# A change to a kernel

A Trainium2 kernel in Tile for eight cores. Each change is traced through the code before it is run; then its result is given, and at the end why.

## The inputs

From the reference program:

~~~python
kernel_name = 'mk_conv_preact_d2_conv_nchw256_cce28f'
~~~

The reference program's inputs, by name, type and shape, before any split over the cores:

~~~text
x: bfloat16 [4, 256, 128, 128]
L0_conv_w_conv: bfloat16 [9, 256]
L0_conv_gamma: bfloat16 [9]
L0_conv_beta: bfloat16 [9]
L1_conv_g_norm: bfloat16 [256]
L1_conv_b_norm: bfloat16 [256]
L1_conv_g_norm1: bfloat16 [64]
L1_conv_b_norm1: bfloat16 [64]
L1_conv_W_in: bfloat16 [256, 64]
L1_conv_W_conv: bfloat16 [128, 1, 4]
L1_conv_b_conv: bfloat16 [128]
L1_conv_W_xproj: bfloat16 [36, 128]
L1_conv_W_dt: bfloat16 [128, 4]
L1_conv_b_dt: bfloat16 [128]
L1_conv_A_log: bfloat16 [128, 16]
L1_conv_D_par: bfloat16 [128]
L1_conv_W_outp: bfloat16 [64, 128]
L1_conv_skip_scale: bfloat16 [1]
L1_conv_W_fc1: bfloat16 [256, 64]
L1_conv_b_fc1: bfloat16 [256]
L1_conv_W_fc2: bfloat16 [64, 256]
L1_conv_b_fc2: bfloat16 [64]
L1_conv_W_out: bfloat16 [256, 256]
L1_conv_bn_g: bfloat16 [256]
L1_conv_bn_b: bfloat16 [256]
L1_conv_bn_mean: bfloat16 [256]
L1_conv_bn_var: bfloat16 [256]
~~~

## The kernel

This version passes the check below. Parts that the changes do not touch are left out, as marked.

~~~python
from contextlib import ExitStack
import concourse.bass as bass
import concourse.tile as tile
from concourse import mybir
from concourse.masks import make_identity
F32 = mybir.dt.float32
BF16 = mybir.dt.bfloat16
ACT = mybir.ActivationFunctionType
ALU = mybir.AluOpType
AX = mybir.AxisListType
L = 16384
# ... lines 12 to 20 stand in the diff
        "x": (("core_a", "core_b"), "hbm", None, None),
        "L0_conv_w_conv": (None, "hbm"),
        "L1_conv_g_norm": h,
        "L1_conv_b_norm": h,
        "L1_conv_W_out": ("hbm", None),
        "L1_conv_bn_g": h,
        "L1_conv_bn_b": h,
        "L1_conv_bn_mean": h,
        "L1_conv_bn_var": h,
    }
def kernel(tc, ins, outs):
    nc = tc.nc
    with ExitStack() as es:
        Body(tc, nc, ins, outs[0], es).run()
class Body:
    def __init__(self, tc, nc, ins, out, es):
        self.tc, self.nc, self.ins, self.out, self.es = tc, nc, ins, out, es
    def col(self, ap, n, name, dt=F32):
        nc = self.nc
        raw = self.wk.tile([n, 1], BF16, name=name + "_r")
        nc.sync.dma_start(out=raw[:], in_=ap.unsqueeze(1))
        t = self.cp.tile([n, 1], dt, name=name)
        nc.vector.tensor_copy(t[:], raw[:])
        return t
    def transpose(self, src, m, n, dst):
        nc = self.nc
        ps = self.ps.tile([128, 128], BF16, name="tps", tag="tps")
        nc.tensor.transpose(ps[:n, :m], src, self.ident[:m, :m])
        nc.vector.tensor_copy(dst, ps[:n, :m])
    def rstd(self, out, var):
        nc = self.nc
        nc.vector.tensor_scalar(out, var, 0.0, EPS, ALU.max, ALU.add)
        nc.scalar.activation(out, out, ACT.Sqrt)
        nc.vector.reciprocal(out, out)
    def run(self):
        tc, nc, es = self.tc, self.nc, self.es
        self.cp = es.enter_context(tc.tile_pool(name="const", bufs=1))
        self.dr = es.enter_context(tc.tile_pool(name="dr", bufs=1, space=bass.MemoryType.DRAM))
        self.pid = nc.sync.partition_id()
        self.pid_v = nc.vector.partition_id()
        with ExitStack() as s2:
            self.wk = s2.enter_context(tc.tile_pool(name="wk", bufs=1))
            self.ps = s2.enter_context(
                tc.tile_pool(name="ps", bufs=2, space=bass.MemoryType.PSUM)
            )
            self.load_x()
            self.masks()
            self.layer0()
            self.weights()
            self.gn2_ln()
        self.main()
    def load_x(self):
        nc = self.nc
        self.x = self.wk.tile([128, 128, 128], BF16, name="xraw")
        for i in range(8):
            nc.sync.dma_start(
                out=self.x[:, 16 * i : 16 * i + 16, :],
                in_=self.ins["x"][0, :, 16 * i : 16 * i + 16, :],
            )
    def masks(self):
        nc, cp, wk = self.nc, self.cp, self.wk
        idf = wk.tile([128, 128], F32, name="idf")
        make_identity(nc, idf[:])
        self.ident = cp.tile([128, 128], BF16, name="ident")
        nc.vector.tensor_copy(self.ident[:], idf[:])
        gm = wk.tile([128, 16], F32, name="gm")
        nc.vector.reduce_sum(gm[:], idf[:].rearrange("p (g d) -> p g d", g=16), axis=AX.X)
        self.g8 = wk.tile([128, 16, 8], F32, name="g8")
        nc.vector.tensor_scalar_mul(
            self.g8[:], gm[:].unsqueeze(2).to_broadcast([128, 16, 8]), 1.0 / 8.0
        )
        hm = wk.tile([128, 2], F32, name="hm")
        nc.vector.reduce_sum(hm[:], idf[:].rearrange("p (s d) -> p s d", s=2), axis=AX.X)
        self.b64 = cp.tile([128, 2, 64], BF16, name="b64")
        nc.vector.tensor_scalar_mul(
            self.b64[:], hm[:].unsqueeze(2).to_broadcast([128, 2, 64]), 1.0 / 64.0
        )
        self.one16 = cp.tile([16, 128], BF16, name="one16")
        nc.vector.memset(self.one16[:], 1.0)
        self.epsc = cp.tile([128, 1], F32, name="epsc")
# ... lines 101 to 103 left out
    def group_norm_coef(self, mean, ex2, name):
        nc, wk = self.nc, self.wk
        st = wk.tile([128, 2], F32, name=name + "_st")
        nc.vector.tensor_copy(st[:, 0:1], mean)
        nc.vector.tensor_copy(st[:, 1:2], ex2)
        ps = self.ps.tile([128, 2], F32, name=name + "_ps", tag="small")
        nc.tensor.matmul(
            ps[:], self.g8[:].rearrange("p a b -> p (a b)"), st[:], start=True, stop=True
# ... lines 112 to 123 left out
    def layer0(self):
# ... lines 125 to 129 left out
        for hb in range(16):
            rows = x[:, 8 * hb : 8 * hb + 8, :]
            nc.vector.tensor_reduce(
                pool16[:, hb, :],
                rows.rearrange("p hi (wb wi) -> p wb hi wi", wi=8),
                axis=AX.XY,
                op=ALU.add,
            )
            nc.scalar.activation(
                junk[:],
                rows.rearrange("p a b -> p (a b)"),
# ... lines 141 to 153 left out
        nc.vector.tensor_scalar(
            xp[:], pool16[:].rearrange("p a b -> p (a b)"), r64[:], t[:], ALU.mult, ALU.add
# ... lines 156 to 165 left out
        every = wk.tile([128, 8, 18], F32, name="sg_every")
        with tc.collective(
            replica_groups=[list(range(8))], shared_outs=[every[:]], sems=1
        ) as cc:
            inc = cc.remote_dma_broadcast_einops(
                every[:],
# ... lines 172 to 175 left out
            cc.wait_inc(cc.sems[0], inc, acquire=[every[:]])
# ... lines 177 to 181 left out
        for i in range(8):
            nc.scalar.activation(
# ... lines 184 to 186 left out
                bias=t[:],
                scale=r[:],
            )
        ev = every[:].rearrange("p (b h) f -> p b h f", h=2)
# ... lines 191 to 194 left out
        sq = wk.tile([128, 8, 9], F32, name="sigsq")
        nc.vector.tensor_mul(sq[:], sig[:], sig[:])
        st = wk.tile([128, 2, 9], F32, name="sigst")
        nc.vector.reduce_sum(st[:, 0, :], sig[:].rearrange("p b o -> p o b"), axis=AX.X)
        nc.vector.reduce_sum(st[:, 1, :], sq[:].rearrange("p b o -> p o b"), axis=AX.X)
        ps = self.ps.tile([128, 18], F32, name="sigps", tag="small")
        nc.tensor.matmul(
            ps[:], self.ones[:], st[:].rearrange("p a b -> p (a b)"), start=True, stop=True
# ... lines 203 to 208 left out
        rs = wk.tile([128, 9], F32, name="sigrs")
        self.rstd(rs[:], var[:])
        gb = wk.tile([128, 2, 9], BF16, name="sggb")
        nc.scalar.dma_start(
            out=gb[:, 0, :], in_=self.ins["L0_conv_gamma"][:].partition_broadcast(128)
        )
        nc.scalar.dma_start(
            out=gb[:, 1, :], in_=self.ins["L0_conv_beta"][:].partition_broadcast(128)
        )
        nc.vector.tensor_mul(rs[:], rs[:], gb[:, 0, :])
        sg = wk.tile([128, 9], F32, name="sg")
        nc.vector.tensor_copy(sg[:], sig[:, bass.ds(self.pid_v, 1), :].squeeze(1))
        nc.vector.tensor_sub(sg[:], sg[:], mv[:, 0, :])
        nc.vector.tensor_mul(sg[:], sg[:], rs[:])
        nc.vector.tensor_add(sg[:], sg[:], gb[:, 1, :])
        dg = wk.tile([128, 9, 128], BF16, name="dg")
        for k in range(9):
            nc.vector.tensor_scalar_mul(dg[:, k, :], self.ident[:], sg[:, k : k + 1])
        self.x1 = self.wk.tile([128, 2, L // 2], BF16, name="x1")
        self.x1d = self.dr.tile([128, 2, L // 2], BF16, name="x1d")
        self.bn = wk.tile([128, 64, 6], F32, name="bn2")
        for j in range(32):
# ... lines 231 to 240 left out
            xo = self.x1[:, :, 256 * j : 256 * j + 256]
# ... lines 242 to 246 left out
            for par in range(2):
                nc.vector.bn_stats(self.bn[:, 2 * j + par, :], xo[:, par, :])
            if j % 4 == 3:
                sl = slice(1024 * (j // 4), 1024 * (j // 4) + 1024)
                nc.sync.dma_start(out=self.x1d[:, :, sl], in_=self.x1[:, :, sl])
    def weights(self):
        nc, cp, wk, ins = self.nc, self.cp, self.wk, self.ins
        g = lambda k: ins["L1_conv_" + k][tuple(slice(None) for _ in ins["L1_conv_" + k].shape)]
# ... lines 255 to 265 left out
        tmp = wk.tile([128, 4, 128], BF16, name="taptmp")
        for j in range(4):
            nc.vector.tensor_scalar_mul(
                tmp[:, j, :], w2[:, 0, :, :].rearrange("p a b -> p (a b)"), wcf[:, j : j + 1]
            )
            self.transpose(tmp[:, j, :], 128, 128, self.tap[:, j, :])
        self.wz = cp.tile([128, 128], BF16, name="wz")
        self.transpose(w2[:, 1, :, :].rearrange("p a b -> p (a b)"), 128, 128, self.wz[:])
        self.b_conv = self.col(g("b_conv"), 128, "b_conv")
        self.b_dt = self.col(g("b_dt"), 128, "b_dt")
# ... lines 276 to 279 left out
        self.wbc = cp.tile([128, 32], BF16, name="wbc")
        nc.vector.tensor_copy(self.wbc[:], wxT[:, 4:36])
# ... lines 282 to 285 left out
        ps = self.ps.tile([128, 128], F32, name="wps", tag="small")
        nc.tensor.matmul(ps[:], wx[0:4, :], wdT[:], start=True, stop=True)
        self.wdt = cp.tile([128, 128], BF16, name="wdt")
        nc.vector.tensor_copy(self.wdt[:], ps[:])
        al = wk.tile([128, 16], BF16, name="al")
        nc.scalar.dma_start(out=al[:], in_=g("A_log")[:, :])
        self.A = cp.tile([128, 16], F32, name="A")
        nc.scalar.activation(self.A[:], al[:], ACT.Exp)
        nc.vector.tensor_scalar_mul(self.A[:], self.A[:], -1.0)
        dp = self.col(g("D_par"), 128, "D_par")
        self.dD = cp.tile([128, 128], BF16, name="dD")
        nc.vector.tensor_scalar_mul(self.dD[:], self.ident[:], dp[:])
# ... lines 298 to 304 left out
        self.wop = cp.tile([128, 2, 128], BF16, name="wop")
        nc.vector.memset(self.wop[:], 0.0)
        for s in range(2):
            nc.vector.tensor_scalar(
                self.wop[:, s, 64 * s : 64 * s + 64], woT[:], mo[:], None, ALU.subtract
# ... lines 310 to 314 left out
        for dup in range(2):
            nc.scalar.dma_start(
                out=gb1[64 * dup : 64 * dup + 64, 0:1], in_=g("g_norm1")[:].unsqueeze(1)
            )
            nc.scalar.dma_start(
                out=gb1[64 * dup : 64 * dup + 64, 1:2], in_=g("b_norm1")[:].unsqueeze(1)
            )
            for hh in range(2):
                nc.scalar.dma_start(
                    out=f1[:, hh, dup, :], in_=g("W_fc1")[128 * hh : 128 * hh + 128, :]
# ... lines 325 to 328 left out
        for hh in range(2):
            self.transpose(
                f1[:, hh, :, :].rearrange("p a b -> p (a b)"), 128, 128, fc1r[:, hh, :]
            )
            nc.vector.tensor_scalar_mul(self.fc1[:, hh, :], fc1r[:, hh, :], g1[:])
            b = self.col(g("b_fc1")[128 * hh : 128 * hh + 128], 128, "b_fc1_%d" % hh)
            ps = self.ps.tile([128, 1], F32, name="wps", tag="small")
            nc.tensor.matmul(ps[:], fc1r[0:64, hh, :], gb1[0:64, 1:2], start=True, stop=True)
            nc.vector.tensor_add(b[:], b[:], ps[:])
            self.b_fc1.append(b)
# ... lines 339 to 342 left out
        for hh in range(2):
            for s in range(2):
                self.transpose(
                    f2[:, 128 * hh : 128 * hh + 128],
                    64,
                    128,
                    self.fc2[:, s, hh, 64 * s : 64 * s + 64],
                )
        skr = wk.tile([128, 1], BF16, name="skr")
        nc.scalar.dma_start(out=skr[:], in_=g("skip_scale")[:].partition_broadcast(128))
# ... lines 353 to 355 left out
        nc.vector.tensor_scalar_mul(self.dskip[:], self.ident[:], skf[:])
        w = wk.tile([128, 256], BF16, name="wout")
# ... lines 358 to 360 left out
        self.wout = cp.tile([128, 2, 128], BF16, name="woutT")
        for hh in range(2):
            self.transpose(
                wp[:, 2 * hh : 2 * hh + 2, :].rearrange("p a b -> p (a b)"),
                128,
                128,
                self.wout[:, hh, :],
            )
        b2 = wk.tile([128, 1], BF16, name="b2")
        for dup in range(2):
            nc.scalar.dma_start(out=b2[64 * dup : 64 * dup + 64, :], in_=g("b_fc2")[:].unsqueeze(1))
        ps = self.ps.tile([128, 1], F32, name="wps", tag="small")
        for hh in range(2):
            nc.tensor.matmul(ps[:], self.wout[:, hh, :], b2[:], start=hh == 0, stop=hh == 1)
        bg, bb = self.col(g("bn_g"), 128, "bn_g"), self.col(g("bn_b"), 128, "bn_b")
        bm, bv = self.col(g("bn_mean"), 128, "bn_mean"), self.col(g("bn_var"), 128, "bn_var")
        self.osc = cp.tile([128, 1], F32, name="osc")
        self.rstd(self.osc[:], bv[:])
        nc.vector.tensor_mul(self.osc[:], self.osc[:], bg[:])
        self.osh = cp.tile([128, 1], F32, name="osh")
        nc.vector.tensor_sub(self.osh[:], ps[:], bm[:])
        nc.vector.tensor_mul(self.osh[:], self.osh[:], self.osc[:])
        nc.vector.tensor_add(self.osh[:], self.osh[:], bb[:])
        self.lnR = cp.tile([5, 128], BF16, name="lnR")
        self.lnM = cp.tile([5, 128], BF16, name="lnM")
        nc.vector.memset(self.lnR[:], 0.0)
        nc.vector.memset(self.lnM[:], 0.0)
        for i in range(2):
            nc.scalar.dma_start(out=self.lnR[i : i + 1, :], in_=g("g_norm")[:].unsqueeze(0))
            nc.scalar.dma_start(out=self.lnM[2 + i : 3 + i, :], in_=g("g_norm")[:].unsqueeze(0))
        nc.scalar.dma_start(out=self.lnM[4:5, :], in_=g("b_norm")[:].unsqueeze(0))
    def gn2_ln(self):
        tc, nc, wk = self.tc, self.nc, self.wk
        mv = wk.tile([128, 2], F32, name="mv2")
        nc.vector.bn_aggr(mv[:], self.bn[:].rearrange("p a b -> p (a b)"))
        ex2 = wk.tile([128, 1], F32, name="ex22")
        nc.vector.tensor_mul(ex2[:], mv[:, 0:1], mv[:, 0:1])
        nc.vector.tensor_add(ex2[:], ex2[:], mv[:, 1:2])
        r, t = self.group_norm_coef(mv[:, 0:1], ex2[:], "gn2")
        self.gn2 = self.cp.tile([128, 2], F32, name="gn2rt")
        nc.vector.tensor_copy(self.gn2[:, 0:1], r[:])
        nc.vector.tensor_copy(self.gn2[:, 1:2], t[:])
        sel = wk.tile([128, 32, 32], BF16, name="selrow")
        nc.vector.memset(sel[:], 0.0)
        for j in range(32):
            nc.vector.memset(sel[:, j, j : j + 1], 1.0)
        stp = self.ps.tile([32, 2, 512], F32, name="stp", tag="stp", bufs=1)
        for j in range(32):
            par, k0 = j // 16, 512 * (j % 16)
            src = self.x1[:, par, k0 : k0 + 512]
            xg = wk.tile([128, 512], BF16, name="lnxg", bufs=3)
            dst = xg[:]
            nc.vector.tensor_scalar(dst, src, r[:], t[:], ALU.mult, ALU.add)
            sq = wk.tile([128, 512], BF16, name="lnsq", bufs=3)
            nc.scalar.activation(sq[:], src, ACT.Square, bias=t[:], scale=r[:])
            nc.tensor.matmul(stp[:, 0, :], sel[:, j, :], dst, start=j == 0, stop=j == 31)
            nc.tensor.matmul(stp[:, 1, :], sel[:, j, :], sq[:], start=j == 0, stop=j == 31)
        mine = wk.tile([32, 1024], F32, name="ln_mine")
        nc.vector.tensor_copy(mine[:], stp[:].rearrange("p a b -> p (a b)"))
        every = self.dr.tile([8, 32, 1024], F32, name="ln_every")
        with tc.collective(
            replica_groups=[list(range(8))], shared_outs=[every[:]], sems=1
        ) as cc:
            inc = cc.remote_dma_broadcast_einops(
                every[:], mine[:], remote_sem=cc.sems[0], repeat="R p f -> S R p f"
            )
            cc.wait_inc(cc.sems[0], inc, acquire=[every[:]])
        pair = wk.tile([32, 2, 1024], F32, name="ln_pair")
        self.pb = nc.sync.snap(self.pid // 2)
        nc.sync.dma_start(
            out=pair[:], in_=every[:].rearrange("(b h) p f -> b p h f", h=2)[bass.ds(self.pb, 1), :, :, :].squeeze(0)
        )
        tot = wk.tile([32, 2, 512], F32, name="ln_tot")
        nc.vector.tensor_add(tot[:].rearrange("p a b -> p (a b)"), pair[:, 0, :], pair[:, 1, :])
        nc.vector.tensor_scalar_mul(tot[:], tot[:], 1.0 / 256.0)
        var = wk.tile([32, 512], F32, name="ln_var")
        nc.vector.tensor_mul(var[:], tot[:, 0, :], tot[:, 0, :])
        nc.vector.tensor_sub(var[:], tot[:, 1, :], var[:])
        rr = wk.tile([32, 512], F32, name="ln_rr")
        self.rstd(rr[:], var[:])
        mr = wk.tile([32, 512], F32, name="ln_mr")
        nc.vector.tensor_mul(mr[:], tot[:, 0, :], rr[:])
        nc.vector.tensor_scalar_mul(mr[:], mr[:], -1.0)
        rows = wk.tile([32, 5, 512], BF16, name="ln_rows")
        for i, v in ((0, rr), (2, mr)):
            nc.vector.tensor_copy(rows[:, i, :], v[:])
            nc.vector.tensor_sub(rows[:, i + 1, :], v[:], rows[:, i, :])
        nc.vector.memset(rows[:, 4, :], 1.0)
        self.rows = self.dr.tile([5, 32, 512], BF16, name="rows_d")
        nc.sync.dma_start(out=self.rows[:].rearrange("i j f -> j i f"), in_=rows[:])
# ... lines 451 to 508 stand in the diff
            nc.vector.tensor_copy(xs[:, :, 0:2], self.xs_prev[:, :, K : K + 2])
        self.xs_prev = xs
        nc.vector.tensor_scalar(
            xs[:, :, 2:], xs[:, :, 2:], self.gn2[:, 0:1], self.gn2[:, 1:2], ALU.mult, ALU.add
        )
        for par in range(2):
# ... lines 515 to 535 stand in the diff
                    nc.tensor.matmul(
# ... lines 537 to 687 stand in the diff
                pp = slice(64 * s, 64 * s + 64)
                for hh in range(2):
                    ps = self.pm.tile([128, K], F32, name="pf1", tag="m")
                    nc.tensor.matmul(
                        ps[:], self.fc1[pp, hh, :], ymn[pp, par, :], start=True, stop=True
                    )
# ... lines 694 to 699 stand in the diff
            )
            for s in range(2):
                for hh in range(2):
                    nc.tensor.matmul(
                        ps[:], self.fc2[:, s, hh, :], hg[:, s, hh, :],
# ... lines 705 to 717 stand in the diff
        ) as cc:
            inc = cc.remote_dma_broadcast_einops(
# ... lines 720 to 745 stand in the diff
~~~

## The check

Each version is built for the chip and then run in the instruction-level simulator with its race detector on. The run must end, and the outputs must be finite and agree with the reference within bounds. A version can fail by a data race, a semaphore race, a deadlock, NaN or inf, wrong values, a read of memory that it has not written, or a refusal by the build. The simulator fills memory that was never written with NaN and refuses most reads of bytes that still belong to an earlier tile. Tile gives a tile its slot at its first write; tiles of one tag take their slots in the order in which the code first writes them, while other ready work may be reordered; a deadlock over slots is found when the kernel is built.

## Change 1, to the kernel above

~~~diff
--- before.py
+++ after.py
@@ -12,9 +12,10 @@
 T = 1024
 K = T // 2
 NCH = L // T
-GN = 4
+GN = 2
 NU = 16 // GN
 EPS = 1e-5
+LNEXP = "natural_log_exp_and_others"
 def input_shard_spec():
     h = ("hbm",)
     return {
@@ -451,58 +452,152 @@
     def main(self):
         tc, nc = self.tc, self.nc
         P = lambda name, bufs, **k: self.es.enter_context(tc.tile_pool(name=name, bufs=bufs, **k))
-        self.pre = P("pre", 3)
-        self.grp = P("grp", 2)
+        self.pre = P("pre", 2)
+        self.grp = P("grp", 4)
         self.hpool = P("hpool", 1)
         self.post = P("post", 1)
         self.drm = P("drm", 3, space=bass.MemoryType.DRAM)
         PS = bass.MemoryType.PSUM
-        self.pb_ = P("pbp", 3, space=PS)
-        self.pm = P("pm", 3, space=PS)
+        self.pb_ = P("pbp", 2, space=PS)
+        self.pm = P("pm", 2, space=PS)
         self.py = P("py", 1, space=PS)
         self.hprev = {}
         self.st = {}
         self.xs_prev = None
-        units = [(c, s, q) for c in range(NCH) for s in range(2) for q in range(NU)]
-        n = len(units)
         self.u = {}
-        pu = 2 * NU
-        with tc.manual_schedule(engines={mybir.EngineType.Activation}):
-            self.prestage(0)
+        self.units = [(c, q) for c in range(NCH) for q in range(NU)]
+        n = len(self.units)
+        with tc.manual_schedule():
+            self.load_chunk(0)
+            self.drain(self.ln_apply(0))
+            self.load_chunk(1)
+            self.drain(self.silu_block(0), self.inputs(0))
+            self.tasks = []
+            self.wait_exps = []
+            self.blocked = False
             for i in range(-3, n + 2):
-                if 0 <= i + 3 < n:
-                    self.load(units[i + 3])
-                if 0 <= i + 2 < n:
-                    self.exps(units[i + 2])
-                    self.bx(units[i + 2])
-                if 0 <= i + 1 < n:
-                    self.abx(units[i + 1])
-                if 0 <= i < n:
-                    self.scan(units[i])
-                if 0 <= i + 1 < n:
-                    self.ca(units[i + 1])
-                if 0 <= i < n:
-                    self.ho(units[i])
-                if 0 <= i - 1 < n:
-                    self.yacc(units[i - 1])
-                c, j = divmod(i, pu)
-                if j == 2 and c + 1 < NCH:
-                    self.prestage(c + 1)
-                if j == 6 and c >= 1:
-                    self.poststage(c - 1)
-                    if c > 1:
-                        self.final(c - 2)
-            self.poststage(NCH - 1)
-            self.final(NCH - 2)
-            self.final(NCH - 1)
-    def prestage(self, c):
+                self.step(i)
+            c = NCH - 1
+            self.drain(self.post_ln(c), self.gelu_block(c))
+            self.load_pair(c - 1)
+            self.load_pair(c)
+            self.drain(self.silu_block(None, c - 1), self.silu_block(None, c))
+            self.store_out(c - 1)
+            self.store_out(c)
+    def drain(self, *gens):
+        for g in gens:
+            for _ in g:
+                pass
+    def chunk_tasks(self, c):
+        more = c + 1 < NCH
+        t = {}
+        def add(slot, per, gen):
+            t.setdefault(slot, []).append((per, gen))
+        if c >= 2:
+            add(2, 1, self.call(lambda: self.load_pair(c - 2)))
+        if more:
+            add(1, 1, self.ln_apply(c + 1))
+        if c >= 1:
+            add(6, 1, self.post_ln(c - 1))
+        add(12, 3, self.act_block(self.silu_block(c + 1 if more else None, c - 2 if c >= 2 else None)))
+        if more:
+            add(18, 1, self.inputs(c + 1))
+        if c >= 1:
+            add(22, 3, self.act_block(self.gelu_block(c - 1)))
+        if more:
+            add(27, 1, self.call(lambda: self.load_chunk(c + 2) if c + 2 < NCH else None))
+        if c >= 2:
+            add(30, 1, self.call(lambda: self.store_out(c - 2)))
+        return t
+    def call(self, f):
+        f()
+        yield
+    def act_block(self, gen):
+        self.blocked = True
+        for _ in gen:
+            yield
+        self.nc.scalar.preload_act_table_set(LNEXP)
+        self.blocked = False
+        yield
+    def slot(self, i, k):
+        c, j = divmod(i, NU)
+        t = 4 * j + k
+        if 0 <= c < NCH:
+            if t == 0:
+                self.sched = self.chunk_tasks(c)
+            self.tasks += self.sched.pop(t, [])
+        live = []
+        for per, gen in self.tasks:
+            done = False
+            for _ in range(per):
+                if next(gen, self) is self:
+                    done = True
+                    break
+            if not done:
+                live.append((per, gen))
+        self.tasks = live
+        if not self.blocked:
+            for f in self.wait_exps:
+                f()
+            self.wait_exps = []
+    def step(self, i):
+        units = self.units
+        U = lambda k: units[i + k] if 0 <= i + k < len(units) else None
+        if U(3):
+            self.load(U(3), "B")
+        if U(2):
+            self.load(U(2), "C")
+        if U(-1):
+            self.hc(U(-1))
+        if U(2):
+            self.bx_pool(U(2))
+        if i == -3:
+            self.wait_exps += self.exps(units[0], "a") + self.exps(units[1], "a")
+            self.wait_exps += self.exps(units[0], "ap") + self.exps(units[1], "ap")
+            self.wait_exps += self.exps(units[2], "a")
+        ex = []
+        if i >= 0:
+            if U(2):
+                ex += self.exps(U(2), "ap")
+            if U(3):
+                ex += self.exps(U(3), "a")
+        for k in range(4):
+            if ex:
+                self.wait_exps.append(ex.pop(0))
+            if k < 3:
+                if U(0):
+                    self.bp(U(0), k + 1)
+            elif U(1):
+                self.bp(U(1), 0)
+            if U(0):
+                self.scan(U(0), k)
+            if k == 0 and U(1):
+                self.abx(U(1))
+            if k == 1 and U(2):
+                self.bx_dve(U(2))
+            if k == 2 and U(1):
+                self.ca(U(1))
+            if k == 3 and U(0):
+                self.ho(U(0))
+            if U(-1):
+                self.yacc(U(-1), k)
+            un = U(-2)
+            if un and un[1] == NU - 1 and k < 2:
+                self.yg(un[0], k)
+            self.slot(i, k)
+    def load_chunk(self, c):
         nc, pre = self.nc, self.pre
         k0 = c * K
-        rows = pre.tile([5, 2, K], BF16, name="rowsc", bufs=2)
+        rows = pre.tile([5, 2, K], BF16, name="rowsc", bufs=1)
         for par in range(2):
             nc.sync.dma_start(out=rows[:, par, :], in_=self.rows[:, 16 * par + c, :])
-        xs = pre.tile([128, 2, 2 + K], BF16, name="xs")
+        xs = pre.tile([128, 2, 2 + K], BF16, name="xs", bufs=3)
         nc.sync.dma_start(out=xs[:, :, 2:], in_=self.x1d[:, :, k0 : k0 + K])
+        self.st[c] = dict(xs=xs, rows=rows)
+    def ln_apply(self, c):
+        nc, pre = self.nc, self.pre
+        st = self.st[c]
+        xs, rows = st["xs"], st["rows"]
         if c == 0:
             nc.vector.memset(xs[:, :, 0:2], 0.0)
         else:
@@ -515,21 +610,29 @@
             v = xs[:, par, 2:]
             pr = self.pm.tile([128, K], F32, name="pr", tag="m")
             nc.tensor.matmul(pr[:], self.lnR[:], rows[:, par, :], start=True, stop=True)
-            tmp = pre.tile([128, K], F32, name="lntmp", bufs=2)
-            nc.vector.tensor_mul(tmp[:], pr[:], v)
             pmm = self.pm.tile([128, K], F32, name="pmm", tag="m")
             nc.tensor.matmul(pmm[:], self.lnM[:], rows[:, par, :], start=True, stop=True)
+            yield
+            tmp = pre.tile([128, K], F32, name="lntmp", bufs=1)
+            nc.vector.tensor_mul(tmp[:], pr[:], v)
             nc.vector.tensor_add(v, pmm[:], tmp[:])
-        st = self.st[c] = dict(xs=xs)
-        taps = (
-            ((1, 2), (0, 1), (1, 1), (0, 0)),
-            ((0, 1), (1, 1), (0, 0), (1, 0)),
-        )
-        for s in range(2):
-            pp = slice(64 * s, 64 * s + 64)
-            xc = pre.tile([128, 2, K], BF16, name="xc")
-            zs = pre.tile([128, 2, K], BF16, name="zs")
-            for par in range(2):
+    def silu_block(self, c, cf=None):
+        nc, pre, post = self.nc, self.pre, self.post
+        pieces = []
+        if c is not None:
+            st = self.st[c]
+            xs = st["xs"]
+            xc = st["xc"] = pre.tile([128, 2, 2, K], BF16, name="xc")
+            zs = st["zs"] = pre.tile([128, 2, 2, K], BF16, name="zs")
+            dt = st["dt"] = pre.tile([128, 3, 2, K], BF16, name="dt")
+            bc = st["bc"] = pre.tile([32, 2, 2, K], BF16, name="bc", bufs=1)
+            bd = st["bd"] = self.drm.tile([32, 2, 2, K], BF16, name="bd")
+            taps = (
+                ((1, 2), (0, 1), (1, 1), (0, 0)),
+                ((0, 1), (1, 1), (0, 0), (1, 0)),
+            )
+            def f_xc(s, par):
+                pp = slice(64 * s, 64 * s + 64)
                 ps = self.pm.tile([128, K], F32, name="pxc", tag="m")
                 for j in range(4):
                     sp, sh = taps[par][j]
@@ -537,151 +640,131 @@
                         ps[:], self.tap[pp, j, :], xs[pp, sp, 2 - sh : 2 - sh + K],
                         start=j == 0, stop=j == 3,
                     )
-                nc.scalar.activation(xc[:, par, :], ps[:], ACT.Silu, bias=self.b_conv[:])
+                nc.scalar.activation(xc[:, s, par, :], ps[:], ACT.Silu, bias=self.b_conv[:])
+            def f_z(s, par):
+                pp = slice(64 * s, 64 * s + 64)
                 ps = self.pm.tile([128, K], F32, name="pz", tag="m")
                 nc.tensor.matmul(ps[:], self.wz[pp, :], xs[pp, par, 2:], start=True, stop=True)
-                nc.scalar.activation(zs[:, par, :], ps[:], ACT.Silu)
-            st[s] = dict(xc=xc, zs=zs)
+                nc.scalar.activation(zs[:, s, par, :], ps[:], ACT.Silu)
+            def f_bc(s, par):
+                ps = self.pm.tile([32, K], F32, name="pbc", tag="m")
+                nc.tensor.matmul(ps[:], self.wbc[:], xc[:, s, par, :], start=True, stop=True)
+                nc.scalar.copy(bc[:, s, par, :], ps[:])
+                if s == 1 and par == 1:
+                    nc.sync.dma_start(out=bd[:], in_=bc[:])
+            def f_dt(s, par):
+                ps = self.pm.tile([128, K], F32, name="pdt", tag="m")
+                nc.tensor.matmul(ps[:], self.wdt[:], xc[:, s, par, :], start=True, stop=True)
+                nc.scalar.activation(dt[:, par, s, :], ps[:], ACT.Softplus, bias=self.b_dt[:])
+        if cf is not None:
+            sl = post.tile([128, 2, K], BF16, name="sl")
+            x1 = post.tile([128, 2, K], BF16, name="x1c")
+            nc.sync.dma_start(out=x1[:], in_=self.x1d[:, :, cf * K : cf * K + K])
+            pair = self.st[cf]["pair"]
+            def f_out(par):
+                ps = self.pm.tile([128, K], F32, name="pfin", tag="m")
+                for hh in range(2):
+                    nc.tensor.matmul(
+                        ps[:], self.wout[:, hh, :], pair[:, hh, par * K : par * K + K],
+                        start=hh == 0, stop=hh == 1,
+                    )
+                nc.scalar.activation(
+                    sl[:, par, :], ps[:], ACT.Silu, bias=self.osh[:], scale=self.osc[:]
+                )
+            pieces = [(f_out, (0,)), (f_out, (1,))]
+        if c is not None:
+            sp4 = [(s, par) for s in range(2) for par in range(2)]
+            for a in sp4:
+                pieces.append((f_xc, a))
+            for a in sp4:
+                pieces.append((f_z, a))
+            z = pieces[-4:]
+            pieces = pieces[:-4]
+            xcs, pieces = pieces[-4:], pieces[:-4]
+            for a, b in zip(xcs, z):
+                pieces += [a, b]
+            for a in sp4:
+                pieces.append((f_bc, a))
+            for a in sp4:
+                pieces.append((f_dt, a))
+        for f, a in pieces:
+            f(*a)
+            yield
+        if cf is not None:
+            o = post.tile([128, K, 2], BF16, name="o")
+            nc.vector.tensor_add(o[:].rearrange("p k t -> p t k"), sl[:], x1[:])
+            every = self.drm.tile([8, 128, T], BF16, name="o_every", bufs=2)
+            self.gather(every, o[:].rearrange("p a b -> p (a b)"))
+            self.st[cf]["o_every"] = every
+            if c is None:
+                return
+    def inputs(self, c):
+        nc, pre = self.nc, self.pre
+        st = self.st[c]
+        dt, xc, bc = st["dt"], st["xc"], st["bc"]
+        u = st["u"] = pre.tile([128, 2, 2, K], BF16, name="u")
+        ucb = st["ucb"] = pre.tile([128, 2, K], BF16, name="ucb", bufs=1)
+        nc.vector.tensor_add(dt[:, 2], dt[:, 0], dt[:, 1])
+        nc.vector.tensor_mul(
+            u[:], dt[:, 0:2, :, :].rearrange("p t s k -> p s t k"), xc[:]
+        )
+        yield
         for s in range(2):
-            d = st[s]
-            dt = pre.tile([128, 3, K], BF16, name="dt")
-            u = pre.tile([128, 2, K], BF16, name="u")
-            for par in range(2):
-                ps = self.pm.tile([128, K], F32, name="pdt", tag="m")
-                nc.tensor.matmul(ps[:], self.wdt[:], d["xc"][:, par, :], start=True, stop=True)
-                nc.scalar.activation(dt[:, par, :], ps[:], ACT.Softplus, bias=self.b_dt[:])
-            nc.vector.tensor_add(dt[:, 2, :], dt[:, 0, :], dt[:, 1, :])
-            nc.vector.tensor_mul(u[:], dt[:, 0:2, :], d["xc"][:])
-            bd = self.drm.tile([32, 2, K], BF16, name="bd")
-            bc = pre.tile([32, 2, K], BF16, name="bc", bufs=2)
+            ps = self.pm.tile([16, K], F32, name="pc0", tag="m")
+            nc.tensor.matmul(ps[:], self.wbc[:, 16:32], xc[:, s, 0, :], start=True, stop=True)
             cb = pre.tile([16, K], BF16, name="cb", bufs=1)
-            for par in range(2):
-                ps = self.pm.tile([32, K], F32, name="pbc", tag="m")
-                nc.tensor.matmul(
-                    ps[:], self.wbc[:], d["xc"][:, par, :], start=True, stop=True
-                )
-                nc.scalar.copy(bc[:, par, :], ps[:])
-            nc.sync.dma_start(out=bd[:], in_=bc[:])
-            ps = self.pm.tile([16, K], F32, name="pc0", tag="m")
-            nc.tensor.matmul(ps[:], self.wbc[:, 16:32], d["xc"][:, 0, :], start=True, stop=True)
-            nc.vector.tensor_mul(cb[:], bc[0:16, 0, :], ps[:])
+            nc.vector.tensor_mul(cb[:], bc[0:16, s, 0, :], ps[:])
+            yield
             ps = self.pm.tile([128, K], F32, name="pcb", tag="m")
             nc.tensor.matmul(ps[:], self.one16[:], cb[:], start=True, stop=True)
-            ucb = pre.tile([128, K], BF16, name="ucb")
-            nc.vector.tensor_mul(ucb[:], ps[:], u[:, 0, :])
-            d.update(dt=dt, u=u, bd=bd, ucb=ucb)
-    def load(self, un):
-        nc, grp = self.nc, self.grp
-        c, s, q = un
-        bd = self.st[c][s]["bd"]
-        w = self.u[un] = {}
-        for name, r0 in (("B", GN * q), ("C", 16 + GN * q)):
-            t = w[name] = grp.tile([128, GN, 2, K], BF16, name="rep" + name, bufs=4)
-            nc.sync.dma_start(
-                out=t[:].rearrange("p n t k -> p (n t k)"),
-                in_=bd[r0 : r0 + GN, :, :]
-                .rearrange("n t k -> (n t k)")
-                .partition_broadcast(128),
-            )
-    def exps(self, un):
-        nc, grp = self.nc, self.grp
-        c, s, q = un
-        dt = self.st[c][s]["dt"]
-        w = self.u[un]
-        w["a"] = grp.tile([128, GN, 2, K], BF16, name="aeo")
-        w["ap"] = grp.tile([128, GN, K], F32, name="ap")
-        for n in range(GN):
-            sc = self.A[:, GN * q + n : GN * q + n + 1]
-            nc.scalar.activation(w["a"][:, n, :, :], dt[:, 0:2, :], ACT.Exp, scale=sc)
-            nc.scalar.activation(w["ap"][:, n, :], dt[:, 2, :], ACT.Exp, scale=sc)
-    def rep(self, t, n=GN):
-        return t.unsqueeze(1).to_broadcast([128, n, K])
-    def bx(self, un):
-        nc = self.nc
-        c, s, q = un
-        u, B = self.st[c][s]["u"], self.u[un]["B"]
-        nc.gpsimd.tensor_mul(B[:, :, 0, :], B[:, :, 0, :], self.rep(u[:, 0, :]))
-        nc.vector.tensor_mul(B[:, 1:, 1, :], B[:, 1:, 1, :], self.rep(u[:, 1, :], GN - 1))
-        nc.gpsimd.tensor_mul(B[:, 0, 1, :], B[:, 0, 1, :], u[:, 1, :])
-    def abx(self, un):
-        w = self.u[un]
-        B = w["B"]
-        self.nc.vector.tensor_mul(B[:, :, 0, :], B[:, :, 0, :], w["a"][:, :, 1, :])
-    def scan(self, un):
-        nc, grp = self.nc, self.grp
-        c, s, q = un
-        w = self.u[un]
-        h = w["h"] = grp.tile([128, GN, 2 + K], BF16, name="h", bufs=3)
-        hp = self.hprev.get((s, q))
-        if hp is None:
-            nc.vector.memset(h[:, :, 1:2], 0.0)
-        else:
-            nc.vector.tensor_copy(h[:, :, 1:2], hp[:])
-        for n in range(GN):
-            bp = self.pb_.tile([128, K], F32, name="bp")
-            nc.tensor.matmul(bp[:], self.ident[:], w["B"][:, n, 1, :], start=True, stop=False)
-            nc.tensor.matmul(bp[:], self.ident[:], w["B"][:, n, 0, :], start=False, stop=True)
-            nc.vector.tensor_tensor_scan(
-                h[:, n, 2:], w["ap"][:, n, :], bp[:], h[:, n, 1:2], ALU.mult, ALU.add
-            )
-        if c + 1 < NCH:
-            hc = self.hpool.tile([128, GN, 1], BF16, name="hc%d%d" % (s, q))
-            nc.vector.tensor_copy(hc[:], h[:, :, K + 1 : K + 2])
-            self.hprev[s, q] = hc
-    def ca(self, un):
-        w = self.u[un]
-        C = w["C"]
-        self.nc.vector.tensor_mul(C[:, :, 0, :], C[:, :, 0, :], w["a"][:, :, 0, :])
-    def ho(self, un):
-        nc = self.nc
-        w = self.u[un]
-        C, h = w["C"], w["h"]
-        nc.gpsimd.tensor_mul(C[:, :, 0, :], C[:, :, 0, :], h[:, :, 1 : 1 + K])
-        nc.vector.tensor_mul(C[:, :, 1, :], C[:, :, 1, :], h[:, :, 2:])
-    def yacc(self, un):
-        nc = self.nc
-        c, s, q = un
-        d, C = self.st[c][s], self.u.pop(un)["C"]
-        if q == 0:
-            y = d["y"] = self.py.tile([128, 2, K], F32, name="y")
-            for par in range(2):
-                nc.tensor.matmul(
-                    y[:, par, :], self.dD[:], d["xc"][:, par, :], start=True, stop=False
-                )
-            nc.tensor.matmul(y[:, 0, :], self.ident[:], d["ucb"][:], start=False, stop=False)
-        y = d["y"]
-        for n in range(GN):
-            last = q == NU - 1 and n == GN - 1
-            for par in range(2):
-                nc.tensor.matmul(
-                    y[:, par, :], self.ident[:], C[:, n, par, :], start=False, stop=last
-                )
-        if q == NU - 1:
-            yg = d["yg"] = self.pre.tile([128, 2, K], BF16, name="yg", bufs=4)
-            nc.vector.tensor_mul(yg[:], y[:], d["zs"][:])
-    def poststage(self, c):
-        tc, nc, post = self.tc, self.nc, self.post
+            yield
+            nc.vector.tensor_mul(ucb[:, s, :], ps[:], u[:, s, 0, :])
+    def post_ln(self, c):
+        nc, post = self.nc, self.post
         st = self.st[c]
-        ymn = post.tile([128, 2, K], BF16, name="ymn")
-        for par in range(2):
+        yg = st["yg"]
+        ymn = st["ymn"] = post.tile([128, 2, K], BF16, name="ymn")
+        w = {}
+        def a(par):
             ps = self.pm.tile([128, K], F32, name="pym", tag="m")
             for s in range(2):
                 nc.tensor.matmul(
-                    ps[:], self.wop[:, s, :], st[s]["yg"][:, par, :], start=s == 0, stop=s == 1
+                    ps[:], self.wop[:, s, :], yg[:, s, par, :], start=s == 0, stop=s == 1
                 )
             yc = post.tile([128, K], BF16, name="yc", bufs=2)
             nc.scalar.copy(yc[:], ps[:])
-            sq = post.tile([128, K], BF16, name="ysq", bufs=2)
+            sq = post.tile([128, K], BF16, name="ysq")
             nc.scalar.activation(sq[:], ps[:], ACT.Square)
+            w[par] = [yc, sq]
+        def b(par):
             pv = self.pm.tile([128, K], F32, name="pv", tag="m")
             nc.tensor.matmul(
-                pv[:], self.b64[:].rearrange("p a b -> p (a b)"), sq[:], start=True, stop=True
-            )
-            rs = post.tile([128, K], F32, name="yrs", bufs=2)
+                pv[:], self.b64[:].rearrange("p a b -> p (a b)"), w[par][1][:],
+                start=True, stop=True,
+            )
+            rs = post.tile([128, K], F32, name="yrs")
             nc.scalar.activation(rs[:], pv[:], ACT.Ln, bias=self.epsc[:])
             nc.scalar.activation(rs[:], rs[:], ACT.Exp, scale=-0.5)
-            nc.vector.tensor_mul(ymn[:, par, :], yc[:], rs[:])
-        xi = post.tile([128, 2, K], BF16, name="xi", bufs=2)
+            w[par].append(rs)
+        def d(par):
+            nc.vector.tensor_mul(ymn[:, par, :], w[par][0][:], w[par][2][:])
+        a(0)
+        yield
+        yield
+        b(0)
+        yield
+        a(1)
+        d(0)
+        yield
+        yield
+        b(1)
+        yield
+        d(1)
+    def gelu_block(self, c):
+        nc, post = self.nc, self.post
+        st = self.st[c]
+        ymn = st["ymn"]
+        xi = post.tile([128, 2, K], BF16, name="xi")
         for par in range(2):
             hg = post.tile([128, 2, 2, K], BF16, name="hg")
             for s in range(2):
@@ -694,6 +777,7 @@
                     nc.scalar.activation(
                         hg[:, s, hh, :], ps[:], ACT.Gelu, bias=self.b_fc1[hh][:]
                     )
+                    yield
             ps = self.pm.tile([128, K], F32, name="pf2", tag="m")
             nc.tensor.matmul(
                 ps[:], self.dskip[:], st["xs"][:, par, 2:], start=True, stop=False
@@ -705,13 +789,23 @@
                         start=False, stop=s == 1 and hh == 1,
                     )
             nc.scalar.copy(xi[:, par, :], ps[:])
-        every = self.drm.tile([8, 128, T], BF16, name="xi_every", bufs=2)
+            yield
+        every = st["xi_every"] = self.drm.tile([8, 128, T], BF16, name="xi_every", bufs=2)
         self.gather(every, xi[:].rearrange("p a b -> p (a b)"))
-        pair = post.tile([128, 2, T], BF16, name="xi_pair", bufs=1)
-        nc.sync.dma_start(
-            out=pair[:], in_=every[:].rearrange("(b h) p f -> b p h f", h=2)[bass.ds(self.pb, 1), :, :, :].squeeze(0)
-        )
-        st["pair"] = pair
+    def load_pair(self, c):
+        st = self.st[c]
+        pair = st["pair"] = self.post.tile([128, 2, T], BF16, name="xi_pair")
+        self.nc.sync.dma_start(
+            out=pair[:],
+            in_=st["xi_every"][:]
+            .rearrange("(b h) p f -> b p h f", h=2)[bass.ds(self.pb, 1), :, :, :]
+            .squeeze(0),
+        )
+    def store_out(self, c):
+        dst = self.out.rearrange("b (h p) y x -> (b h) p (y x)", h=2)
+        self.nc.sync.dma_start(
+            out=dst[:, :, c * T : c * T + T], in_=self.st.pop(c)["o_every"][:]
+        )
     def gather(self, every, mine):
         with self.tc.collective(
             replica_groups=[list(range(8))], shared_outs=[every[:]], sems=1
@@ -720,26 +814,125 @@
                 every[:], mine, remote_sem=cc.sems[0], repeat="R p f -> S R p f"
             )
             cc.wait_inc(cc.sems[0], inc, acquire=[every[:]])
-    def final(self, c):
-        nc, post = self.nc, self.post
-        st = self.st.pop(c)
-        k0 = c * K
-        sl = post.tile([128, 2, K], BF16, name="sl")
-        for par in range(2):
-            ps = self.pm.tile([128, K], F32, name="pfin", tag="m")
-            for hh in range(2):
+    def load(self, un, name):
+        nc, grp = self.nc, self.grp
+        c, q = un
+        bd = self.st[c]["bd"]
+        w = self.u.setdefault(un, {})
+        r0 = GN * q + (16 if name == "C" else 0)
+        t = w[name] = grp.tile([128, GN, 2, 2, K], BF16, name="rep" + name)
+        nc.sync.dma_start(
+            out=t[:].rearrange("p n s t k -> p (n s t k)"),
+            in_=bd[r0 : r0 + GN].rearrange("n s t k -> (n s t k)").partition_broadcast(128),
+        )
+    def exps(self, un, which):
+        nc, grp = self.nc, self.grp
+        c, q = un
+        def one(n):
+            dt = self.st[c]["dt"]
+            w = self.u.setdefault(un, {})
+            if which not in w:
+                w[which] = (
+                    grp.tile([128, GN, 2, 2, K], BF16, name="aeo", bufs=3)
+                    if which == "a"
+                    else grp.tile([128, GN, 2, K], F32, name="ap", bufs=3)
+                )
+            src = dt[:, 0:2] if which == "a" else dt[:, 2]
+            sc = self.A[:, GN * q + n : GN * q + n + 1]
+            nc.scalar.activation(w[which][:, n], src, ACT.Exp, scale=sc)
+        return [lambda n=n: one(n) for n in range(GN)]
+    def rep(self, t):
+        return t.unsqueeze(1).to_broadcast([128, GN, 2, K])
+    def bx_pool(self, un):
+        nc = self.nc
+        u, B = self.st[un[0]]["u"], self.u[un]["B"]
+        nc.gpsimd.tensor_mul(B[:, :, :, 0, :], B[:, :, :, 0, :], self.rep(u[:, :, 0, :]))
+        nc.gpsimd.tensor_mul(B[:, 0, 0, 1, :], B[:, 0, 0, 1, :], u[:, 0, 1, :])
+    def bx_dve(self, un):
+        nc = self.nc
+        u, B = self.st[un[0]]["u"], self.u[un]["B"]
+        nc.vector.tensor_mul(
+            B[:, :, 1, 1, :], B[:, :, 1, 1, :],
+            u[:, 1, 1, :].unsqueeze(1).to_broadcast([128, GN, K]),
+        )
+        nc.vector.tensor_mul(B[:, 1, 0, 1, :], B[:, 1, 0, 1, :], u[:, 0, 1, :])
+    def abx(self, un):
+        w = self.u[un]
+        B = w["B"]
+        a = w["a"][:].rearrange("p n t s k -> p t n s k")
+        self.nc.vector.tensor_mul(B[:, :, :, 0, :], B[:, :, :, 0, :], a[:, 1])
+    def ca(self, un):
+        w = self.u[un]
+        C = w["C"]
+        a = w["a"][:].rearrange("p n t s k -> p t n s k")
+        self.nc.vector.tensor_mul(C[:, :, :, 0, :], C[:, :, :, 0, :], a[:, 0])
+    def bp(self, un, k):
+        nc = self.nc
+        n, s = divmod(k, 2)
+        w = self.u[un]
+        bp = self.pb_.tile([128, K], F32, name="bp")
+        nc.tensor.matmul(bp[:], self.ident[:], w["B"][:, n, s, 1, :], start=True, stop=False)
+        nc.tensor.matmul(bp[:], self.ident[:], w["B"][:, n, s, 0, :], start=False, stop=True)
+        w["bp", k] = bp
+    def scan(self, un, k):
+        nc, grp = self.nc, self.grp
+        c, q = un
+        n, s = divmod(k, 2)
+        w = self.u[un]
+        if k == 0:
+            h = w["h"] = grp.tile([128, GN, 2, 2 + K], BF16, name="h", bufs=2)
+            hp = self.hprev.get(q)
+            if hp is None:
+                nc.vector.memset(h[:, :, :, 1:2], 0.0)
+            else:
+                nc.vector.tensor_copy(h[:, :, :, 1:2], hp[:])
+        h = w["h"]
+        nc.vector.tensor_tensor_scan(
+            h[:, n, s, 2:], w["ap"][:, n, s, :], w["bp", k][:], h[:, n, s, 1:2],
+            ALU.mult, ALU.add,
+        )
+        if k == 3 and c + 1 < NCH:
+            hc = self.hpool.tile([128, GN, 2, 1], BF16, name="hc%d" % q)
+            nc.vector.tensor_copy(hc[:], h[:, :, :, K + 1 : K + 2])
+            self.hprev[q] = hc
+    def ho(self, un):
+        w = self.u[un]
+        C, h = w["C"], w["h"]
+        self.nc.vector.tensor_mul(C[:, :, :, 1, :], C[:, :, :, 1, :], h[:, :, :, 2:])
+    def hc(self, un):
+        w = self.u[un]
+        C, h = w["C"], w["h"]
+        self.nc.gpsimd.tensor_mul(C[:, :, :, 0, :], C[:, :, :, 0, :], h[:, :, :, 1 : 1 + K])
+    def yacc(self, un, k):
+        nc = self.nc
+        c, q = un
+        st, C = self.st[c], self.u[un]["C"]
+        odd = [(n, s, 1) for n in range(GN) for s in range(2)]
+        even = [(n, s, 0) for n in range(GN) for s in range(2)]
+        if q == 0:
+            todo = ([], [], odd, even)[k]
+        else:
+            todo = (odd[0:2], odd[2:4], even[0:2], even[2:4])[k]
+        if q == 0 and k == 2:
+            y = st["y"] = self.py.tile([128, 2, 2, K], F32, name="y")
+            for s in range(2):
+                for par in range(2):
+                    nc.tensor.matmul(
+                        y[:, s, par, :], self.dD[:], st["xc"][:, s, par, :],
+                        start=True, stop=False,
+                    )
                 nc.tensor.matmul(
-                    ps[:], self.wout[:, hh, :], st["pair"][:, hh, par * K : par * K + K],
-                    start=hh == 0, stop=hh == 1,
+                    y[:, s, 0, :], self.ident[:], st["ucb"][:, s, :], start=False, stop=False
                 )
-            nc.scalar.activation(
-                sl[:, par, :], ps[:], ACT.Silu, bias=self.osh[:], scale=self.osc[:]
-            )
-        o = post.tile([128, K, 2], BF16, name="o", bufs=2)
-        x1 = post.tile([128, 2, K], BF16, name="x1c")
-        nc.sync.dma_start(out=x1[:], in_=self.x1d[:, :, k0 : k0 + K])
-        nc.vector.tensor_add(o[:].rearrange("p k t -> p t k"), sl[:], x1[:])
-        every = self.drm.tile([8, 128, T], BF16, name="o_every", bufs=2)
-        self.gather(every, o[:].rearrange("p a b -> p (a b)"))
-        dst = self.out.rearrange("b (h p) y x -> (b h) p (y x)", h=2)
-        nc.sync.dma_start(out=dst[:, :, c * T : c * T + T], in_=every[:])
+        for n, s, par in todo:
+            nc.tensor.matmul(
+                st["y"][:, s, par, :], self.ident[:], C[:, n, s, par, :],
+                start=False, stop=q == NU - 1 and n == GN - 1,
+            )
+        if k == 3:
+            self.u.pop(un)
+    def yg(self, c, s):
+        st = self.st[c]
+        if s == 0:
+            st["yg"] = self.pre.tile([128, 2, 2, K], BF16, name="yg", bufs=1)
+        self.nc.vector.tensor_mul(st["yg"][:, s], st["y"][:, s], st["zs"][:, s])
~~~

### Trace

1. Hunks.
   - Constants: `GN` 4→2, so `NU` is 8; `LNEXP` is added.
   - `main`: pool bufs pre 2, grp 4, pb_ 2, pm 2; `manual_schedule()` now names no engine; a slot-driven task list replaces the unit loop.
   - `load_chunk`/`ln_apply`: split from prestage; rowsc 1 buf, xs 3.
   - `silu_block`/`inputs`: both halves s in one tile (xc, zs, dt, bc, bd, u, ucb).
   - `post_ln`/`gelu_block`/`load_pair`/`store_out`: poststage and final split, post tiles with 1 buf.
   - `load`…`yg`: units are (c, q) with s inside; y becomes [128,2,2,K].

2. PSUM. y is 2·2·512·4 = 8 KiB, four banks; bp 2, tag m 2. The sum is 8 of 8. Each `y[:, s, par, :]` is one bank with its own `start=True`. The `stop` condition `n == GN - 1` at q = 7 marks the last matmul of each bank, since todo visits n = 0 before n = 1 for each (s, par). Fits.

3. SBUF, bytes per partition.
   - pre: rowsc 2048, xs 3·2080, lntmp 2048, xc 8192, zs 8192, dt 12288, bc 4096, u 8192, ucb 2048, cb 1024, yg 4096 = 58464.
   - grp: repB 32768, repC 32768, aeo 24576, ap 24576, h 2·4128 = 122944.
   - hpool: 8·32 = 256. post: 23552 (ymn 2048, yc 2048, ysq 1024, yrs 2048, hg 4096, xi 2048, xi_pair 4096, sl, x1c, o 2048 each).
   - Sum 205216. The constants that can be read off come to about 6.5 KB.
   - About 211.7 KB against the about 208 KiB the Trainium skill gives as usable. It fits by a little more than 1 KiB on what is printed; some constants are in left-out lines, so this stays a small risk.

4. Unit pipeline, slots of grp. Question: does a first write ever precede a needed release?
   - repB at step i: load U(3) with U(0), U(1), U(2) live; U(-1)'s last read is `bp(U, 3)` at the previous step's k = 2. Four of four.
   - repC: U(2), U(1), U(0), U(-1); U(-2) ended in yacc one step earlier. Four of four.
   - aeo: `ca(U(1))` at k = 2 is written before that slot's flush of a(U(3)); at most three are live. ap: U(0), U(1), U(2). Three.
   - h: U(-1) and U(0); U(-2) was last read by `hc` a step earlier. Two.
   - bp: k+1 is written before scan k, so two are live; at k = 3 `bp(U(1), 0)` joins bp 3.
   All close.

5. First trips. At i = -3 B(0) loads and wait_exps holds a0, a1, ap0, ap1, a2, flushed at slot(-3, 0). divmod(-3, 8) gives c = -1, so no schedule is consulted. i = -2: B(1), C(0), bx(0). i = -1: abx(0), ca(0), `bp(units[0], 0)`. i = 0: scan(0, 0..3); ap(2) and a(3) are queued, and a(3) takes a0's slot, already read. No key is missing.

6. Blocked exps, middle chunk. The silu task at t = 12 runs 3 pieces per slot: 2 + 16 = 18 pieces end at t = 17, and t = 18 does o, gather, preload and unblocks. ap(5), a(6), ap(6) wait until the flush at t = 18; scan(5) and abx(6) begin at t = 20. The gelu block has 10 yields: t = 22, 23, 24, then unblocked at t = 25; a(8) and ap(8) are flushed there, and abx(8) is at t = 28. Every write is in the code before its read.

7. Chunk handoff. bd(c+1) is stored after `f_bc(1, 1)`, piece 14, t = 16; `load(U(3), "B")` for c+1 is at t = 20. u(c+1) is at t = 18, bx_pool at t = 24. ucb is written at t = 21 and 23, after chunk c's own ucb read at t = 6. dt, xc, u and zs have two slots; zs(c-1) ends with yg at t = 5. xs(c+2) at t = 27 needs xs(c-1), last read by gelu's dskip, which ended at t = 25. rowsc has one slot, and ln_apply ended at t = 3. Closed.

8. y with one slot. `yg(c, 0)` and `yg(c, 1)` run at k = 0 and 1 of the next chunk's j = 1; the new y is first written at k = 2 in `yacc`. The last yacc of c was at j = 0. post_ln starts at t = 6, after yg.

9. Tag m with two slots. ln_apply holds pr and pmm over a yield, t = 1→2 and 2→3; the only other tasks there are load_pair and nothing with PSUM. inputs(c+1) is advanced at t = 18..23; at t = 22 it writes pcb for s = 1 and reads it at t = 23. In between gelu writes three pf1 tiles. Question: can pf1 go on with one slot? Each pf1 is read by its Gelu directly after, so the other slot comes free each time; slots come from a free pool, so pcb need not move. A strict rotation would stick here, but the allocator takes any free slot. Closed on that reading.

10. post, one slot each. ysq: `a(1)` follows `b(0)`, which read it. yrs: `b(1)` follows `d(0)`. hg par 1 follows pf2 par 0. xi_pair in the loop: load at t = 2, f_out at t = 12–13. At the end, however, `self.load_pair(c - 1)` and `self.load_pair(c)` stand together before either f_out. Pair 15 needs pair 14's slot, whose readers are the f_out(14) matmuls, later in the code. Does that cycle?
    The SP queue stalls at pair 15. The f_out(14) matmuls are on TensorE and need pair 14 (already loaded), m slots and ACT's Silu into sl, whose last reader is the earlier add. None needs an SP instruction after the stalled load. x1c(14) waits behind it on SP, and only the o add wants x1c. So f_out(14) runs, the slot frees, pair 15 loads, then x1c(14), o, gather. No cycle if the order is kept per engine, which the former `engines={...Activation}` argument suggests. Under a single global order it would lock.

11. Arithmetic and layout. dt is [t, s, k]; aeo is [n, t, s, k], read through `p t n s k`: abx takes a[:, 1], ca takes a[:, 0], as before. u is [s, t, k], matching B's [n, s, t, k] from bd. Odd B: Pool does (n0, s0), VectorE does s1 for both n, and (n1, s0): four of four, once each. The hc carry per q has its own name; it is read at k = 0 before being rewritten at k = 3. h column 0 is never read.

12. Legality. GpSimd operands (B, C, u, h) are all SBUF. The scan keeps one PSUM tensor input; cb, ucb and yg have one PSUM input each. New VectorE operand pairs start at partition 0. `preload_act_table_set` is a builder call whose definition is not printed; it names a set the Trainium skill lists with exp and ln.

13. xi_every and o_every are DRAM tiles, each written by its gather and read by load_pair or store_out; after the loop the reads left are xi 14 and 15, then o 14 and 15. All cores run the same order.

14. Weighing. No fault is certain. Ranked risks: the paired loads into single-slot xi_pair (deadlock), pcb held beside pf1, and SBUF within about 1 KiB. The riskiest access is the pair 15 load; `nc.tensor.matmul(` in f_out, on another engine and independent of SP, closes it. The forecast is a pass.

Verdict before the run: it passes the check (chance of passing: 66 in 100).

### Result

The version passed the check.

## Why change 1 passed

A near version read memory that it had not written, or went out of bounds:

~~~text
concourse.bass_interp.WorkerFailure: Worker process crashed during simulation: 1 (exit code 1), 2 (exit code 1), 3 (exit code 1), 4 (exit code 1), 5 (exit code 1), 6 (exit code 1), 7 (exit code 1), 8 (exit code 1)
Worker 1 raised RuntimeError: Attempt to read data for sbuf tensor aeo_1484 (id: 221) accessed memory that's potentially conflicting with
- aeo_1320 (line 836, id: 198)
~~~

From that version to this one:

~~~diff
--- before.py
+++ after.py
@@ -500,7 +500,7 @@
         if c >= 1:
             add(6, 1, self.post_ln(c - 1))
-        add(11, 3, self.act_block(self.silu_block(c + 1 if more else None, c - 2 if c >= 2 else None)))
+        add(12, 3, self.act_block(self.silu_block(c + 1 if more else None, c - 2 if c >= 2 else None)))
         if more:
-            add(17, 1, self.inputs(c + 1))
+            add(18, 1, self.inputs(c + 1))
         if c >= 1:
             add(22, 3, self.act_block(self.gelu_block(c - 1)))
@@ -840,5 +840,5 @@
             src = dt[:, 0:2] if which == "a" else dt[:, 2]
             sc = self.A[:, GN * q + n : GN * q + n + 1]
-            nc.scalar.activation(w[which][:, n], src, ACT.Exp, scale=sc); w["d",which,n]=1
+            nc.scalar.activation(w[which][:, n], src, ACT.Exp, scale=sc)
         return [lambda n=n: one(n) for n in range(GN)]
     def rep(self, t):
@@ -860,5 +860,4 @@
         w = self.u[un]
         B = w["B"]
-        if not (("d","a",1) in w and ("d","a",0) in w and ("d","ap",0) in w and ("d","ap",1) in w): print("BAD",un,w.keys())
         a = w["a"][:].rearrange("p n t s k -> p t n s k")
         self.nc.vector.tensor_mul(B[:, :, :, 0, :], B[:, :, :, 0, :], a[:, 1])
~~~

The easiest place to break is an exponential held back while `self.blocked` is set. At j = 2 the queue appends `ap(4)` at t = 8 and 9, then `a(5)` n = 0 at t = 10 and n = 1 at t = 11. `abx` of unit 5 runs at j = 4, k = 0, which is t = 16, before that step's `self.slot(i, k)`.

With `add(12, 3, self.act_block(...))` the block starts at t = 12, so both halves of `a(5)` are flushed by t = 11. What is held is `ap(5)`, `a(6)` and `ap(6)`, flushed at t = 18 (t = 17 with 16 pieces) and first read at t = 20.

The near version had `add(11, 3, ...)`. Tasks run before the flush test, so n = 1 was held at t = 11. Release came in the slot of t = 16 with 16 pieces, or t = 17 with 18; both are after `abx` had been written. Its read covers both n, and half of the tile still held an earlier `aeo`'s bytes.

The message names two `aeo` tiles; with `bufs=3` they are likely units 5 and 2. The rule is from code and message: a reader written before its writer gets no read-after-write edge, and the simulator refuses most reads of an earlier tile's bytes, this one among them.

On a chip. No chip run of this version is shown, and a pass in the simulator leaves that open.

The trace in hindsight. Step 6 decided it: its times (end at t = 17, flush at t = 18, `abx(6)` at t = 20) recount correctly. But it never examined `a(5)`, flushed at t = 11 and read at t = 16, the tight margin; step 14 names the pair 15 load as riskiest instead.

Step 10 is false in "f_out at t = 12–13": both `f_out` pieces come first and three run per slot, so both are at t = 12. Step 1's "post tiles with 1 buf" and step 10's "one slot each" overlook `yc`, which keeps `bufs=2`, as step 3 counts it. Step 9's "A strict rotation would stick here" does not follow if order is kept per engine: between the `pcb` matmul and the `ucb` multiply that frees it, VectorE needs no matmul written after the `pf1` tiles, so the second `pf1` would only wait.

The pass settles that these build and run: pcb held beside pf1, the two final pair loads, and the space total. Step 9's "takes any free slot" was a guess, step 10's order per engine was inferred, and step 3 rested partly on left-out constants.

To carry over. When a schedule withholds queued writes during a window, list the item queued in the window's first slot, and check that its flush is written before the first reader of every part of that tile.
